# First version of a hand-synchronised five-engine kernel: layernorm, 16-head attention with shared keys and values, and a top-2 expert layer over eight batches

A Trainium2 kernel in raw Bass, reviewed for correctness before it was run.

## The reference

~~~python
import numpy as np
import jax
import jax.numpy as jnp
def _softmax(x, axis=-1):
    return jax.nn.softmax(x, axis=axis)
def _gelu(x):
    return jax.nn.gelu(x, approximate=True)
def _silu(x):
    return jax.nn.silu(x)
def _sigmoid(x):
    return jax.nn.sigmoid(x)
def _layernorm(x, axis=-1, eps=1e-05):
    m = jnp.mean(x, axis=axis, keepdims=True)
    v = jnp.var(x, axis=axis, keepdims=True)
    return (x - m) / jnp.sqrt(v + eps)
def _scatter_add(tgt, idx, src, axis=0):
    return tgt.at[idx].add(src)
def _segment_sum(src, seg, n):
    return jax.ops.segment_sum(src, seg, n)
kernel_name = 'mk_prb_d1_jaxref_r8_934f95'
def setup_inputs(seed: int=0):
    np.random.seed(seed)
    _w = jnp.asarray
    def _L0_attn_setup():
        import jax, jax.numpy as jnp
        import numpy as np
        D_MODEL, H, DK, DV = (128, 16, 64, 64)
        key = jax.random.key(seed)
        ks = jax.random.split(key, 9)
        s = lambda fan_in: 1.0 / np.sqrt(fan_in)
        return {'x': jax.random.normal(ks[0], (2, 256, D_MODEL), dtype=jnp.float32), 'Wq': jax.random.uniform(ks[1], (D_MODEL, H * DK), jnp.float32, -s(D_MODEL), s(D_MODEL)), 'bq': jax.random.uniform(ks[2], (H * DK,), jnp.float32, -s(D_MODEL), s(D_MODEL)), 'Wk': jax.random.uniform(ks[3], (D_MODEL, DK), jnp.float32, -s(D_MODEL), s(D_MODEL)), 'bk': jax.random.uniform(ks[4], (DK,), jnp.float32, -s(D_MODEL), s(D_MODEL)), 'Wv': jax.random.uniform(ks[5], (D_MODEL, DV), jnp.float32, -s(D_MODEL), s(D_MODEL)), 'bv': jax.random.uniform(ks[6], (DV,), jnp.float32, -s(D_MODEL), s(D_MODEL)), 'Wo': jax.random.uniform(ks[7], (H * DV, D_MODEL), jnp.float32, -s(H * DV), s(H * DV)), 'bo': jax.random.uniform(ks[8], (D_MODEL,), jnp.float32, -s(H * DV), s(H * DV))}
    _L0_attn_in = _L0_attn_setup()
    def _L0_ffn_setup():
        import jax, jax.numpy as jnp
        import numpy as np
        TOP_K = 2
        EPS = 1e-10
        key = jax.random.key(seed)
        k1, k2, k3, k4 = jax.random.split(key, 4)
        B, S, H, E = (4, 256, 128, 8)
        tokens = jax.random.normal(k1, (B, S, H), dtype=jnp.float32)
        router_w = jax.random.normal(k2, (E, H), dtype=jnp.float32) * (1.0 / np.sqrt(H))
        router_b = jax.random.normal(k3, (E,), dtype=jnp.float32) * 0.01
        expert_weights = jax.random.normal(k4, (E, H, H), dtype=jnp.float32) * (1.0 / np.sqrt(H))
        return {'tokens': tokens, 'router_w': router_w, 'router_b': router_b, 'expert_weights': expert_weights}
    _L0_ffn_in = _L0_ffn_setup()
    _d = {'L0_attn_x': _L0_attn_in['x'], 'L0_attn_Wq': _L0_attn_in['Wq'], 'L0_attn_bq': _L0_attn_in['bq'], 'L0_attn_Wk': _L0_attn_in['Wk'], 'L0_attn_bk': _L0_attn_in['bk'], 'L0_attn_Wv': _L0_attn_in['Wv'], 'L0_attn_bv': _L0_attn_in['bv'], 'L0_attn_Wo': _L0_attn_in['Wo'], 'L0_attn_bo': _L0_attn_in['bo'], 'L0_ffn_router_w': _L0_ffn_in['router_w'], 'L0_ffn_router_b': _L0_ffn_in['router_b'], 'L0_ffn_expert_weights': _L0_ffn_in['expert_weights']}
    _x0 = _d['L0_attn_x']
    _d['L0_attn_x'] = jax.random.normal(jax.random.fold_in(jax.random.key(seed), 1), (8, 512, 128), dtype=_x0.dtype)
    del _x0
    return _d
def reference(L0_attn_x, L0_attn_Wq, L0_attn_bq, L0_attn_Wk, L0_attn_bk, L0_attn_Wv, L0_attn_bv, L0_attn_Wo, L0_attn_bo, L0_ffn_router_w, L0_ffn_router_b, L0_ffn_expert_weights):
    def _L0_attn_ref(x, Wq, bq, Wk, bk, Wv, bv, Wo, bo):
        import jax, jax.numpy as jnp
        import numpy as np
        D_MODEL, H, DK, DV = (128, 16, 64, 64)
        B, S, _ = x.shape
        q = (x @ Wq + bq).reshape(B, S, H, DK)
        k = x @ Wk + bk
        v = x @ Wv + bv
        scores = jnp.einsum('bshd,btd->bhst', q, k) / np.sqrt(DK).astype(x.dtype)
        w = jax.nn.softmax(scores, axis=-1)
        out = jnp.einsum('bhst,btd->bshd', w, v).reshape(B, S, H * DV)
        return out @ Wo + bo
    def _L0_ffn_ref(tokens, router_w, router_b, expert_weights):
        import jax, jax.numpy as jnp
        import numpy as np
        TOP_K = 2
        EPS = 1e-10
        B, S, H = tokens.shape
        E = expert_weights.shape[0]
        logits = jnp.einsum('bsh,eh->bse', tokens, router_w) + router_b
        probs = jax.nn.softmax(logits, axis=-1)
        top_p, top_i = jax.lax.top_k(probs, TOP_K)
        w = top_p / (jnp.sum(top_p, axis=-1, keepdims=True) + EPS)
        x = tokens.reshape(-1, H)
        idx = top_i.reshape(-1, TOP_K)
        wf = w.reshape(-1, TOP_K)
        y_all = jnp.einsum('nh,ehd->ned', x, expert_weights)
        y_k = jnp.take_along_axis(y_all, idx[:, :, None], axis=1)
        out = jnp.einsum('nk,nkh->nh', wf, y_k)
        acc = jnp.clip(jnp.sum(wf, axis=-1), EPS, None)
        out = (out / acc[:, None]).reshape(B, S, H)
        scale = 1.0 + jnp.sum(w, axis=-1, keepdims=True) * EPS
        return out * scale
    x = L0_attn_x
    xn = _layernorm(x, axis=-1)
    x = x + _L0_attn_ref(xn, L0_attn_Wq, L0_attn_bq, L0_attn_Wk, L0_attn_bk, L0_attn_Wv, L0_attn_bv, L0_attn_Wo, L0_attn_bo) + _L0_ffn_ref(xn, L0_ffn_router_w, L0_ffn_router_b, L0_ffn_expert_weights)
    return x
_drawn_inputs = setup_inputs
def setup_inputs(seed=0):
    import zlib
    import numpy as np
    out = dict(_drawn_inputs(seed))
    spreads = {}
    factors = {'L0_attn_Wq': 6.265,
     'L0_attn_bq': 8.0,
     'L0_attn_Wk': 6.35,
     'L0_attn_bk': 64.0,
     'L0_attn_Wv': 3.809,
     'L0_attn_bo': 3.744,
     'L0_attn_bv': 2.719}
    for name, (base, spread) in spreads.items():
        noise = np.random.default_rng([zlib.crc32(name.encode()), seed]).standard_normal(out[name].shape)
        drawn = base * np.exp(spread * noise) if base else spread * noise
        out[name] = jnp.asarray(drawn.astype(out[name].dtype))
    for name, factor in factors.items():
        out[name] = (out[name] * factor).astype(out[name].dtype)
    return out
~~~

## The kernel

A first version; none has passed the check yet.

The kernel computes layernorm, multi-query softmax attention and a top-2 mixture of experts in one pass, and adds both branches to the residual held in `x_sb`. Precision comes from splitting operands into high and low parts, in F32R for projections and scores and in F16 for exponentials and values. The row maximum is folded into the score matmul through a row of ones in `k_lo_even`/`k_lo_odd`. Each engine runs its own software-pipelined stream of per-head slots, with the first and last batch peeled off a `Fori` loop, and semaphores alone order the engines.

~~~python
from contextlib import ExitStack
import concourse.bass as bass
from concourse import mybir
F32 = mybir.dt.float32
F32R = mybir.dt.float32r
F16 = mybir.dt.float16
ALU = mybir.AluOpType
ACT = mybir.ActivationFunctionType
AX = mybir.AxisListType
P = 128
B, S, D = 8, 512, 128
H, DK = 16, 64
EXPERTS = 8
T = S // P
PAIRS = H // 2
UNITS = B * H
HALF = EXPERTS // 2
VW = 2 * DK + 1
VS = VW + 1
LN_EPS = 1e-5
MOE_EPS = 1e-10
EXP_TOP = 8.0
LN_EXP_TOP = 2.0794415416798357
VALUE_TOP = 1024.0
SCALE = float(DK) ** -0.5
GATE_STEPS = 30
KK0 = 0
VV0 = KK0 + 2 * DK
RT0 = VV0 + 2 * DK
WQ0 = RT0 + EXPERTS
WE0 = WQ0 + H * DK
WCOLS = WE0 + EXPERTS * D
BQ0, BK0, BV0, BO0 = 0, PAIRS, PAIRS + 1, PAIRS + 2
RB0 = BO0 + 1
RANK0 = RB0 + EXPERTS
CCOLS = RANK0 + EXPERTS
def live(b, h, ahead):
    return not isinstance(b, int) or 0 <= H * b + h + ahead < UNITS
def build(nc, x, weights, wo, columns, out):
    ctx = ExitStack()
    with ctx:
        def sb(name, shape, dt):
            return ctx.enter_context(nc.sbuf_tensor(name, shape, dt))
        def ps(name, shape, dt=F32):
            return ctx.enter_context(nc.psum_tensor(name, shape, dt))
        def sem(name):
            return ctx.enter_context(nc.semaphore(name))
        w_raw = sb("w_raw", [P, WCOLS], F32)
        w_hi = sb("w_hi", [P, WCOLS], F32R)
        w_lo = sb("w_lo", [P, WCOLS], F32R)
        wo_sb = sb("wo_sb", [P, PAIRS * D], F32)
        cols = sb("cols", [P, CCOLS], F32)
        ident = sb("ident", [P, P], F32)
        exp_bias = sb("exp_bias", [P, 1], F32)
        x_sb = sb("x_sb", [P, B * T * D], F32)
        stats = sb("stats", [P, B * T, 6], F32)
        moments = sb("moments", [P, B * T * 2], F32)
        mean_all = sb("mean_all", [P, B * T], F32)
        var_eps = sb("var_eps", [P, B * T], F32)
        std = sb("std", [P, B * T], F32)
        rstd0 = sb("rstd0", [P, B * T], F32)
        newton = sb("newton", [P, 2, B * T], F32)
        rstd = sb("rstd", [P, B * T], F32)
        xn = sb("xn", [P, T, D], F32)
        xt_hi = sb("xt_hi", [P, S], F32R)
        xt_lo = sb("xt_lo", [P, S], F32R)
        k_hi_next = sb("k_hi_next", [P, S], F32R)
        k_lo_next = sb("k_lo_next", [P, S], F32R)
        k_hi = sb("k_hi", [P, S], F32R)
        k_lo_even = sb("k_lo_even", [P, S], F32R)
        k_lo_odd = sb("k_lo_odd", [P, S], F32R)
        v_t = sb("v_t", [P, S], F32)
        v_absmax = sb("v_absmax", [P, 1], F32)
        v_unit_next = sb("v_unit_next", [P, 1], F32)
        v_unit = sb("v_unit", [P, 1], F32)
        v_scale = sb("v_scale", [P, 1], F32)
        v_scaled = sb("v_scaled", [P, S], F32)
        v_next = sb("v_next", [P, T * VS], F16)
        v_cur = sb("v_cur", [P, T * VS], F16)
        q_even = sb("q_even", [P, 4, S], F32R)
        q_odd = sb("q_odd", [P, 4, S], F32R)
        q_lo = sb("q_lo", [P, 2, S], F32R)
        q_full_even = sb("q_full_even", [P, 4, S], F32R)
        q_full_odd = sb("q_full_odd", [P, 4, S], F32R)
        neg_max = sb("neg_max", [P, 4, T], F32)
        shift_rows = sb("shift_rows", [T, 2, P], F32R)
        e_hi = sb("e_hi", [P, 4, T, S], F16)
        e_lo = sb("e_lo", [P, 4, T, S], F16)
        e_full = sb("e_full", [P, T, S], F32)
        recip = sb("recip", [P, 2, T], F32)
        o_parts = sb("o_parts", [P, 2, T, 2 * DK], F32)
        o_pair = sb("o_pair", [P, 2, T, 2 * DK], F32)
        o_t = sb("o_t", [P, PAIRS, S], F32)
        attn_t = sb("attn_t", [P, S], F32)
        logits = sb("logits", [P, 2, T, EXPERTS], F32)
        probs = sb("probs", [P, 3, T, EXPERTS], F32)
        onehot = sb("onehot", [P, 2, T, EXPERTS], F32)
        rank = sb("rank", [P, T, EXPERTS], F32)
        small = sb("small", [P, 24, T], F32)
        gate_parts = sb("gate_parts", [P, 2, T, EXPERTS], F32)
        gates = sb("gates", [P, T, EXPERTS], F32)
        score_ps = ps("score_ps", [P, 2, S])
        max_ps = ps("max_ps", [P, 2, S])
        pv_ps = ps("pv_ps", [P, 2, S])
        work_ps = ps("work_ps", [P, S])
        shift_ps = ps("shift_ps", [P, S])
        cols_in, w_in, wo_in = sem("cols_in"), sem("w_in"), sem("wo_in")
        x_in = [sem(f"x_in{i}") for i in range(B)]
        consts_set, ident_set = sem("consts_set"), sem("ident_set")
        w_hi_set, w_lo_set = sem("w_hi_set"), sem("w_lo_set")
        var_set, std_set, ln_step, rstd_set = sem("var_set"), sem("std_set"), sem("ln_step"), sem("rstd_set")
        xn_set, xt_up, xt_hi_set, xt_lo_set = sem("xn_set"), sem("xt_up"), sem("xt_hi_set"), sem("xt_lo_set")
        k_up, k_hi_next_set, k_lo_next_set = sem("k_up"), sem("k_hi_next_set"), sem("k_lo_next_set")
        k_hi_set, k_lo_set = sem("k_hi_set"), sem("k_lo_set")
        v_up, v_t_set, v_step, v_scaled_set = sem("v_up"), sem("v_t_set"), sem("v_step"), sem("v_scaled_set")
        vt_up, v_hi_set, v_next_set, v_cur_set = sem("vt_up"), sem("v_hi_set"), sem("v_next_set"), sem("v_cur_set")
        v_unit_set = sem("v_unit_set")
        router_up, logits_set, shifted_set, exp_logits_set, gate_step = (
            sem("router_up"), sem("logits_set"), sem("shifted_set"), sem("exp_logits_set"), sem("gate_step"))
        gates_set = sem("gates_set")
        experts_up, experts_step = sem("experts_up"), sem("experts_step")
        q_up, q_hi_set, q_lo_set = sem("q_up"), sem("q_hi_set"), sem("q_lo_set")
        q_full_in = [sem("q_full_in0"), sem("q_full_in1")]
        max_up, max_set = sem("max_up"), sem("max_set")
        shift_up, shift_row_set = sem("shift_up"), sem("shift_row_set")
        shift_in = [sem("shift_in0"), sem("shift_in1")]
        scores_up, exp_set, e_lo_set = sem("scores_up"), sem("exp_set"), sem("e_lo_set")
        pv_up, recip_set, o_parts_set, o_pair_set = sem("pv_up"), sem("recip_set"), sem("o_parts_set"), sem("o_pair_set")
        ot_up, ot_set = sem("ot_up"), sem("ot_set")
        wo_up, attn_set, final_up, final_set = sem("wo_up"), sem("attn_set"), sem("final_up"), sem("final_set")
        stored = sem("stored")
        def over_batches(eng, body):
            body(0)
            with eng.Fori(1, B - 1) as b:
                body(b)
            body(B - 1)
        block = ctx.enter_context(nc.Block())
        @block.sync
        def _(sp):
            sp.dma_start(x_sb[:, 0:T * D].rearrange("p (t d) -> p t d", t=T),
                         x[0].rearrange("(t p) d -> p t d", p=P)).then_inc(x_in[0], 16)
            sp.dma_start(cols[:, :], columns).then_inc(cols_in, 16)
            sp.dma_start(w_raw[:, :], weights).then_inc(w_in, 16)
            for i in range(1, B):
                sp.dma_start(x_sb[:, i * T * D:(i + 1) * T * D].rearrange("p (t d) -> p t d", t=T),
                             x[i].rearrange("(t p) d -> p t d", p=P)).then_inc(x_in[i], 16)
            sp.dma_start(wo_sb[:, :], wo).then_inc(wo_in, 16)
            def send_queries(j, p):
                n, m = p % 4, p % 2
                sp.wait_ge(q_hi_set, j * 2 + 2)
                sp.wait_ge(q_lo_set, j + 1)
                for dst, src in ((q_full_even[0:DK, n, :], q_even[0:DK, n, :]),
                                 (q_full_even[DK:P, n, :], q_lo[0:DK, m, :]),
                                 (q_full_odd[0:DK, n, :], q_lo[DK:P, m, :]),
                                 (q_full_odd[DK:P, n, :], q_odd[DK:P, n, :])):
                    sp.dma_start(dst.bitcast(F32), src.bitcast(F32)).then_inc(q_full_in[m], 16)
            def send_shift(u, h):
                n = (h // 2) % 4
                sp.wait_ge(shift_row_set, u + 1)
                row = q_even[DK:DK + 1, n, :] if h % 2 == 0 else q_odd[0:1, n, :]
                sp.dma_start(row.bitcast(F32), shift_rows[:, h % 2, :].bitcast(F32)).then_inc(shift_in[h % 2], 16)
            def store(b):
                sp.wait_ge(final_set, b + 1)
                sp.dma_start(out[bass.ds(b, 1)].rearrange("b (t p) d -> p (b t) d", p=P),
                             x_sb[:, bass.ds(b * (T * D), T * D)].rearrange("p (t d) -> p t d", t=T)).then_inc(stored, 16)
            send_queries(0, 0)
            send_queries(1, 1)
            send_shift(0, 0)
            def body(b):
                for h in range(H):
                    if h == 6 and live(b, h, -H):
                        store(b - 1)
                    if live(b, h, 1):
                        send_shift(b * H + h + 1, h + 1)
                    if h % 2 == 0 and live(b, h, 4):
                        send_queries(b * PAIRS + h // 2 + 2, h // 2 + 2)
            over_batches(sp, body)
            store(B - 1)
            sp.wait_ge(stored, 16 * B)
        @block.gpsimd
        def _(pool):
            nc.gpsimd.memset(ident[:, :], 0.0).then_inc(consts_set, 1)
            pool.wait_ge(consts_set, 1)
            nc.gpsimd.affine_select(out=ident[:, :], in_=ident[:, :], compare_op=ALU.not_equal, fill=1.0,
                                    base=0, pattern=[[-1, P]], channel_multiplier=1).then_inc(ident_set, 1)
            nc.gpsimd.memset(exp_bias[:, :], LN_EXP_TOP).then_inc(consts_set, 1)
            nc.gpsimd.memset(k_lo_even[DK:P, :].bitcast(F32), 0.0).then_inc(consts_set, 1)
            nc.gpsimd.memset(k_lo_odd[0:DK, :].bitcast(F32), 0.0).then_inc(consts_set, 1)
            pool.wait_ge(consts_set, 4)
            nc.gpsimd.memset(k_lo_even[DK:DK + 1, :].bitcast(F32), 1.0).then_inc(consts_set, 1)
            nc.gpsimd.memset(k_lo_odd[0:1, :].bitcast(F32), 1.0).then_inc(consts_set, 1)
            nc.gpsimd.memset(v_next[:, :], 1.0).then_inc(consts_set, 1)
            def low_exponentials(u, h, tt):
                pool.wait_ge(exp_set, u * T + (tt + 1))
                nc.gpsimd.tensor_tensor(e_lo[:, h % 4, tt, :], e_full[:, tt, :], e_hi[:, h % 4, tt, :],
                                        ALU.subtract).then_inc(e_lo_set, 1)
            def add_parts(u, h, bank):
                pool.wait_ge(o_parts_set, u * 2 + (bank + 1))
                tiles = slice(2 * bank, 2 * bank + 2)
                head = slice((h % 2) * DK, (h % 2) * DK + DK)
                nc.gpsimd.tensor_tensor(o_pair[:, (h // 2) % 2, tiles, head], o_parts[:, h % 2, tiles, 0:DK],
                                        o_parts[:, h % 2, tiles, DK:2 * DK], ALU.add).then_inc(o_pair_set, 1)
            def slot(b, h):
                u = b * H + h
                if live(b, h, -3):
                    add_parts(u - 3, h - 3, 1)
                for tt in range(T):
                    if live(b, h, 0):
                        low_exponentials(u, h, tt)
                    if tt == 1 and live(b, h, -2):
                        add_parts(u - 2, h - 2, 0)
            def body(b):
                for h in range(H):
                    slot(b, h)
            over_batches(pool, body)
            for h in range(H, H + 3):
                slot(B - 1, h)
        @block.scalar
        def _(act):
            act.wait_ge(w_in, 16)
            nc.scalar.activation(w_hi[:, 0:WE0], w_raw[:, 0:WE0], ACT.Copy).then_inc(w_hi_set, 1)
            nc.scalar.activation(w_hi[:, WE0:], w_raw[:, WE0:], ACT.Copy).then_inc(w_hi_set, 1)
            act.wait_ge(var_set, 1)
            nc.scalar.activation(std[:, :], var_eps[:, :], ACT.Sqrt).then_inc(std_set, 1)
            def xt_high(b):
                act.wait_ge(xt_up, b + 1)
                nc.scalar.activation(xt_hi[:, :], work_ps[:, :], ACT.Copy).then_inc(xt_hi_set, 1)
            def k_high(b):
                act.wait_ge(k_up, b + 1)
                nc.scalar.activation(k_hi_next[:, :], work_ps[:, :], ACT.Identity,
                                     bias=cols[:, BK0:BK0 + 1]).then_inc(k_hi_next_set, 1)
            def k_current(b):
                if live(b, 0, -H):
                    act.wait_ge(scores_up, b * (H * T))
                act.wait_ge(k_hi_next_set, b + 1)
                nc.scalar.activation(k_hi[:, :], k_hi_next[:, :].bitcast(F32), ACT.Copy).then_inc(k_hi_set, 1)
            def v_transposed(b):
                act.wait_ge(v_up, b + 1)
                nc.scalar.activation(v_t[:, :], work_ps[:, :], ACT.Identity,
                                     bias=cols[:, BV0:BV0 + 1]).then_inc(v_t_set, 1)
            def v_high(b):
                act.wait_ge(vt_up, b + 1)
                nc.scalar.activation(v_next[:, :].rearrange("p (t c) -> p t c", t=T)[:, :, 0:DK],
                                     work_ps[:, :].rearrange("p (t c) -> p t c", t=T)[:, :, 0:DK],
                                     ACT.Copy).then_inc(v_hi_set, 1)
            def v_unit_current(b):
                nc.scalar.activation(v_unit[:, :], v_unit_next[:, :], ACT.Copy).then_inc(v_unit_set, 1)
            def exp_logits(b):
                act.wait_ge(shifted_set, b + 1)
                nc.scalar.activation(probs[:, 0, :, :], logits[:, 1, :, :], ACT.Exp).then_inc(exp_logits_set, 1)
            def q_high(j, p):
                act.wait_ge(q_up, j + 1)
                for dst in (q_even, q_odd):
                    nc.scalar.activation(dst[:, p % 4, :], work_ps[:, :], ACT.Identity,
                                         bias=cols[:, BQ0 + p % PAIRS:BQ0 + p % PAIRS + 1]).then_inc(q_hi_set, 1)
            def exponentials(u, h, tt):
                act.wait_ge(scores_up, u * T + (tt + 1))
                nc.scalar.activation(e_hi[:, h % 4, tt, :], score_ps[:, tt % 2, :], ACT.Exp,
                                     bias=exp_bias[:, :], scale=SCALE)
                if not (isinstance(u, int) and u == 0):
                    act.wait_ge(e_lo_set, u * T + (tt - T + 1))
                nc.scalar.activation(e_full[:, tt, :], score_ps[:, tt % 2, :], ACT.Exp,
                                     bias=exp_bias[:, :], scale=SCALE).then_inc(exp_set, 1)
            def out_transposed(j, p):
                act.wait_ge(ot_up, j + 1)
                nc.scalar.activation(o_t[:, p % PAIRS, :], work_ps[:, :], ACT.Copy,
                                     scale=v_unit[:, 0:1]).then_inc(ot_set, 1)
            def attention_out(b):
                act.wait_ge(wo_up, b + 1)
                nc.scalar.activation(attn_t[:, :], work_ps[:, :], ACT.Identity,
                                     bias=cols[:, BO0:BO0 + 1]).then_inc(attn_set, 1)
            act.wait_ge(cols_in, 16)
            act.wait_ge(consts_set, 7)
            xt_high(0)
            k_high(0)
            v_transposed(0)
            v_high(0)
            exp_logits(0)
            q_high(0, 0)
            q_high(1, 1)
            def slot(b, h):
                u = b * H + h
                if h == 0:
                    k_current(b)
                for tt in range(T):
                    if live(b, h, 0):
                        exponentials(u, h, tt)
                    if tt == 0:
                        if h == 4 and live(b, h, -H):
                            attention_out(b - 1)
                        if h == 4 and live(b, h, 0):
                            act.wait_ge(ot_up, b * PAIRS)
                            v_unit_current(b)
                            act.wait_ge(v_unit_set, b + 1)
                        if h == 13 and live(b, h, H):
                            v_transposed(b + 1)
                        if h == 14 and live(b, h, H):
                            v_high(b + 1)
                    if tt == 2:
                        if h % 2 == 0 and live(b, h, 4):
                            q_high(b * PAIRS + h // 2 + 2, h // 2 + 2)
                        if h % 2 == 1 and live(b, h, -5):
                            out_transposed(b * PAIRS + (h - 5) // 2, (h - 5) // 2)
                    if tt == 3:
                        if h == 11 and live(b, h, H):
                            xt_high(b + 1)
                        if h == 12 and live(b, h, H):
                            k_high(b + 1)
                        if h == 15 and live(b, h, H):
                            exp_logits(b + 1)
            def body(b):
                for h in range(H):
                    slot(b, h)
            over_batches(act, body)
            for h in range(H, H + 4):
                slot(B - 1, h)
            attention_out(B - 1)
        @block.tensor
        def _(pe):
            reader = [None]
            def work_bank(next_reader, value):
                if reader[0] is not None:
                    pe.wait_ge(*reader[0])
                reader[0] = (next_reader, value)
            def product(dst, stationary, moving, sem_):
                (s_hi, s_lo), (m_hi, m_lo) = stationary, moving
                nc.tensor.matmul(dst, s_hi, m_hi, start=True, stop=False)
                nc.tensor.matmul(dst, s_hi, m_lo, start=False, stop=False)
                last = nc.tensor.matmul(dst, s_lo, m_hi, start=False, stop=True)
                if sem_ is not None:
                    last.then_inc(sem_, 1)
            def weight(a, n):
                return w_hi[:, a:a + n], w_lo[:, a:a + n]
            def tokens(a, n):
                return xt_hi[:, a:a + n], xt_lo[:, a:a + n]
            def transpose_xn(b):
                work_bank(xt_lo_set, b + 1)
                pe.wait_ge(xn_set, b + 1)
                for t in range(T):
                    last = nc.tensor.transpose(work_ps[:, t * P:(t + 1) * P], xn[:, t, :], ident[:, :])
                last.then_inc(xt_up, 1)
            def project_k(b):
                work_bank(k_lo_next_set, b + 1)
                pe.wait_ge(xt_hi_set, b + 1)
                pe.wait_ge(xt_lo_set, b + 1)
                product(work_ps[:, :], weight(KK0, 2 * DK), tokens(0, S), k_up)
            def project_v(b):
                work_bank(v_t_set, b + 1)
                product(work_ps[:, :], weight(VV0, 2 * DK), tokens(0, S), v_up)
            def transpose_v(b):
                work_bank(v_next_set, b + 1)
                pe.wait_ge(v_scaled_set, b + 1)
                for t in range(T):
                    last = nc.tensor.transpose(work_ps[:, t * P:(t + 1) * P], v_scaled[:, t * P:(t + 1) * P],
                                               ident[:, :])
                last.then_inc(vt_up, 1)
            def route(b):
                work_bank(logits_set, b + 1)
                for t in range(T):
                    product(work_ps[:, t * EXPERTS:(t + 1) * EXPERTS], tokens(t * P, P), weight(RT0, EXPERTS),
                            router_up if t == T - 1 else None)
            def project_q(j, p, b_next):
                work_bank(q_lo_set, j + 1)
                if p % PAIRS == 0:
                    pe.wait_ge(xt_hi_set, b_next + 1)
                    pe.wait_ge(xt_lo_set, b_next + 1)
                product(work_ps[:, :], weight(WQ0 + (p % PAIRS) * P, P), tokens(0, S), q_up)
            def experts(b, item):
                t, half = item // 2, item % 2
                work_bank(experts_step, (b * (2 * T) + (item + 1)) * HALF)
                product(work_ps[:, :], tokens(t * P, P), weight(WE0 + half * S, S), experts_up)
            def maxima(u, h, st):
                j2 = (h // 2) % 2
                if st == 0:
                    pe.wait_ge(q_full_in[j2], q_full_value(u, h))
                if not (isinstance(u, int) and u * T + st < 2):
                    pe.wait_ge(max_set, u * T + (st - 1))
                q = q_full_even if h % 2 == 0 else q_full_odd
                k = k_hi_next if h % H < 2 else k_hi
                nc.tensor.matmul(max_ps[:, st % 2, :], q[:, (h // 2) % 4, st * P:(st + 1) * P], k[:, :],
                                 start=True, stop=True).then_inc(max_up, 1)
            def q_full_value(u, h):
                if isinstance(u, int):
                    return 64 * (u // 4 + 1)
                return (u - h % 4) * 16 + 64
            def shift_row(u, h):
                pe.wait_ge(max_set, u * T + T)
                nc.tensor.transpose(shift_ps[0:T, 0:P], neg_max[:, h % 4, :], ident[:, :]).then_inc(shift_up, 1)
            def scores(u, h, tt):
                if tt == 0:
                    pe.wait_ge(shift_in[h % 2], (u - h % 2) * 8 + 16)
                if not (isinstance(u, int) and u * T + tt < 2):
                    pe.wait_ge(exp_set, u * T + (tt - 1))
                n, keys = (h // 2) % 4, slice(tt * P, (tt + 1) * P)
                full, high, low = ((q_full_even, q_even, k_lo_even) if h % 2 == 0 else (q_full_odd, q_odd, k_lo_odd))
                nc.tensor.matmul(score_ps[:, tt % 2, :], k_hi[:, keys], full[:, n, :], start=True, stop=False)
                nc.tensor.matmul(score_ps[:, tt % 2, :], low[:, keys], high[:, n, :],
                                 start=False, stop=True).then_inc(scores_up, 1)
            def weighted_values(u, h, st):
                bank = st // 2
                if st == 0:
                    pe.wait_ge(e_lo_set, u * T + T)
                if st % 2 == 0 and not (isinstance(u, int) and u == 0):
                    pe.wait_ge(o_parts_set, u * 2 + (bank - 1))
                dst = pv_ps[:, bank, (st % 2) * VS:(st % 2) * VS + VW]
                for tt in range(T):
                    for e in (e_hi, e_lo):
                        last = nc.tensor.matmul(dst, e[:, h % 4, tt, st * P:(st + 1) * P],
                                                v_cur[:, tt * VS:tt * VS + VW],
                                                start=(tt == 0 and e is e_hi), stop=(tt == T - 1 and e is e_lo))
                if st % 2 == 1:
                    last.then_inc(pv_up, 1)
            def transpose_out(j, p):
                work_bank(ot_set, j + 1)
                pe.wait_ge(o_pair_set, j * 4 + 4)
                for t in range(T):
                    last = nc.tensor.transpose(work_ps[:, t * P:(t + 1) * P], o_pair[:, p % 2, t, :], ident[:, :])
                last.then_inc(ot_up, 1)
            def project_out(b):
                work_bank(attn_set, b + 1)
                pe.wait_ge(ot_set, (b + 1) * PAIRS)
                for p in range(PAIRS):
                    last = nc.tensor.matmul(work_ps[:, :], wo_sb[:, p * D:(p + 1) * D], o_t[:, p, :],
                                            start=(p == 0), stop=(p == PAIRS - 1))
                last.then_inc(wo_up, 1)
            def transpose_final(b):
                work_bank(final_set, b + 1)
                pe.wait_ge(attn_set, b + 1)
                for t in range(T):
                    last = nc.tensor.transpose(work_ps[:, t * P:(t + 1) * P], attn_t[:, t * P:(t + 1) * P],
                                               ident[:, :])
                last.then_inc(final_up, 1)
            pe.wait_ge(ident_set, 1)
            transpose_xn(0)
            pe.wait_ge(w_hi_set, 2)
            pe.wait_ge(w_lo_set, 2)
            project_k(0)
            project_v(0)
            transpose_v(0)
            route(0)
            project_q(0, 0, 0)
            project_q(1, 1, 0)
            pe.wait_ge(k_hi_next_set, 1)
            for u in (0, 1):
                for st in range(T):
                    maxima(u, u, st)
            shift_row(0, 0)
            def slot(b, h):
                u = b * H + h
                if h == 0:
                    if live(b, h, -2):
                        weighted_values(u - 2, h - 2, 0)
                    pe.wait_ge(k_hi_set, b + 1)
                    pe.wait_ge(k_lo_set, b + 1)
                if h == 2 and live(b, h, 0):
                    pe.wait_ge(v_cur_set, b + 1)
                if h == 14 and live(b, h, 2):
                    pe.wait_ge(k_hi_next_set, b + 2)
                for tt in range(T):
                    if live(b, h, 0):
                        scores(u, h, tt)
                    if live(b, h, -2) and not (h == 0 and tt == 0):
                        weighted_values(u - 2, h - 2, tt)
                    if live(b, h, 2):
                        maxima(u + 2, h + 2, tt)
                    if tt == 0:
                        if h == 4 and live(b, h, -H):
                            pe.wait_ge(wo_in, 16)
                            project_out(b - 1)
                        if h == 5 and live(b, h, -H):
                            transpose_final(b - 1)
                        if h == 13 and live(b, h, H):
                            project_v(b + 1)
                        if h == 14 and live(b, h, H):
                            transpose_v(b + 1)
                    if tt == 1 and live(b, h, 1):
                        shift_row(u + 1, h + 1)
                    if tt == 2:
                        if h % 2 == 0 and live(b, h, 4):
                            project_q(b * PAIRS + h // 2 + 2, h // 2 + 2, b + 1)
                        if h % 2 == 1 and live(b, h, -5):
                            transpose_out(b * PAIRS + (h - 5) // 2, (h - 5) // 2)
                    if tt == 3:
                        if 1 <= h <= EXPERTS and live(b, h, 0):
                            experts(b, h - 1)
                        if h == 11 and live(b, h, H):
                            transpose_xn(b + 1)
                        if h == 12 and live(b, h, H):
                            project_k(b + 1)
                        if h == 14 and live(b, h, H):
                            route(b + 1)
            def body(b):
                reader[0] = (logits_set, b + 1)
                if isinstance(b, int) and b == 0:
                    reader[0] = (q_lo_set, 2)
                for h in range(H):
                    slot(b, h)
            over_batches(pe, body)
            for h in range(H, H + 4):
                slot(B - 1, h)
            project_out(B - 1)
            transpose_final(B - 1)
        @block.vector
        def _(dve):
            gate = [0, 0]
            def step(ins):
                gate[1] += 1
                ins.then_inc(gate_step, 1)
                dve.wait_ge(gate_step, gate[0] * GATE_STEPS + gate[1])
            def wide(a):
                return a.rearrange("p (t o) -> p t o", o=1).broadcast_to([P, T, EXPERTS])
            for i in range(B):
                dve.wait_ge(x_in[i], 16)
                for t in range(T):
                    n = i * T + t
                    nc.vector.bn_stats(stats[:, n, :], x_sb[:, n * D:(n + 1) * D]).then_inc(ln_step, 1)
            for n in range(B * T):
                dve.wait_ge(ln_step, n + 1)
                nc.vector.bn_aggr(moments[:, 2 * n:2 * n + 2], stats[:, n, :]).then_inc(ln_step, 1)
            steps = 2 * B * T
            dve.wait_ge(ln_step, steps)
            pairs = moments[:, :].rearrange("p (n c) -> p n c", c=2)
            nc.vector.tensor_copy(mean_all[:, :], pairs[:, :, 0]).then_inc(ln_step, 1)
            nc.vector.tensor_scalar(var_eps[:, :], pairs[:, :, 1], LN_EPS, None, ALU.add).then_inc(var_set, 1)
            dve.wait_ge(w_hi_set, 1)
            nc.vector.tensor_tensor(w_lo[:, 0:WE0], w_raw[:, 0:WE0], w_hi[:, 0:WE0].bitcast(F32),
                                    ALU.subtract).then_inc(w_lo_set, 1)
            dve.wait_ge(w_hi_set, 2)
            nc.vector.tensor_tensor(w_lo[:, WE0:], w_raw[:, WE0:], w_hi[:, WE0:].bitcast(F32),
                                    ALU.subtract).then_inc(w_lo_set, 1)
            dve.wait_ge(std_set, 1)
            nc.vector.reciprocal(rstd0[:, :], std[:, :]).then_inc(ln_step, 1)
            dve.wait_ge(ln_step, steps + 2)
            nc.vector.tensor_tensor(newton[:, 0, :], rstd0[:, :], rstd0[:, :], ALU.mult).then_inc(ln_step, 1)
            dve.wait_ge(ln_step, steps + 3)
            nc.vector.scalar_tensor_tensor(out=newton[:, 1, :], in0=newton[:, 0, :], scalar=-0.5, in1=var_eps[:, :],
                                           op0=ALU.mult, op1=ALU.mult).then_inc(ln_step, 1)
            dve.wait_ge(ln_step, steps + 4)
            nc.vector.scalar_tensor_tensor(out=rstd[:, :], in0=newton[:, 1, :], scalar=1.5, in1=rstd0[:, :],
                                           op0=ALU.add, op1=ALU.mult).then_inc(rstd_set, 1)
            dve.wait_ge(rstd_set, 1)
            dve.wait_ge(cols_in, 16)
            dve.wait_ge(consts_set, 7)
            for t in range(T):
                nc.vector.tensor_copy(rank[:, t, :], cols[:, RANK0:RANK0 + EXPERTS]).then_inc(ln_step, 1)
            dve.wait_ge(ln_step, steps + 4 + T)
            def normalise(b):
                for t in range(T):
                    n = b * T + t
                    last = nc.vector.tensor_scalar(xn[:, t, :], x_sb[:, bass.ds(n * D, D)], mean_all[:, bass.ds(n, 1)],
                                                   rstd[:, bass.ds(n, 1)], ALU.subtract, ALU.mult)
                last.then_inc(xn_set, 1)
            def xt_low(b):
                dve.wait_ge(xt_hi_set, b + 1)
                nc.vector.tensor_tensor(xt_lo[:, :], work_ps[:, :], xt_hi[:, :].bitcast(F32),
                                        ALU.subtract).then_inc(xt_lo_set, 1)
            def k_low(b):
                dve.wait_ge(k_hi_next_set, b + 1)
                nc.vector.scalar_tensor_tensor(out=k_lo_next[:, :], in0=work_ps[:, :], scalar=cols[:, BK0:BK0 + 1],
                                               in1=k_hi_next[:, :].bitcast(F32), op0=ALU.add,
                                               op1=ALU.subtract).then_inc(k_lo_next_set, 1)
            def k_current(b):
                if live(b, 0, -H):
                    dve.wait_ge(scores_up, b * (H * T))
                dve.wait_ge(k_lo_next_set, b + 1)
                nc.vector.tensor_copy(k_lo_even[0:DK, :], k_lo_next[0:DK, :].bitcast(F32))
                nc.vector.tensor_copy(k_lo_odd[DK:P, :], k_lo_next[DK:P, :].bitcast(F32)).then_inc(k_lo_set, 1)
            def scale_v(b):
                dve.wait_ge(v_t_set, b + 1)
                nc.vector.tensor_reduce(v_absmax[:, :], v_t[:, :], AX.X, ALU.max,
                                        apply_absolute_value=True).then_inc(v_step, 1)
                dve.wait_ge(v_step, b * 3 + 1)
                nc.vector.tensor_scalar(v_unit_next[:, :], v_absmax[:, :], 1e-30, 1.0 / VALUE_TOP, ALU.max,
                                        ALU.mult).then_inc(v_step, 1)
                dve.wait_ge(v_step, b * 3 + 2)
                nc.vector.reciprocal(v_scale[:, :], v_unit_next[:, :]).then_inc(v_step, 1)
                dve.wait_ge(v_step, b * 3 + 3)
                nc.vector.tensor_scalar(v_scaled[:, :], v_t[:, :], v_scale[:, 0:1], None,
                                        ALU.mult).then_inc(v_scaled_set, 1)
            def v_low(b):
                dve.wait_ge(v_hi_set, b + 1)
                nxt = v_next[:, :].rearrange("p (t c) -> p t c", t=T)
                nc.vector.tensor_tensor(nxt[:, :, DK:2 * DK],
                                        work_ps[:, :].rearrange("p (t c) -> p t c", t=T)[:, :, 0:DK],
                                        nxt[:, :, 0:DK], ALU.subtract).then_inc(v_next_set, 1)
            def v_current(b):
                if live(b, 0, -H):
                    dve.wait_ge(pv_up, b * (2 * H))
                nc.vector.tensor_copy(v_cur[:, :], v_next[:, :]).then_inc(v_cur_set, 1)
            def shift_logits(b):
                dve.wait_ge(router_up, b + 1)
                bias = cols[:, RB0:RB0 + EXPERTS].rearrange("p (o e) -> p o e", o=1).broadcast_to([P, T, EXPERTS])
                nc.vector.tensor_tensor(logits[:, 0, :, :],
                                        work_ps[:, 0:T * EXPERTS].rearrange("p (t e) -> p t e", t=T),
                                        bias, ALU.add).then_inc(logits_set, 1)
                dve.wait_ge(logits_set, b + 1)
                gate[:] = b, 0
                step(nc.vector.tensor_reduce(small[:, 0, :], logits[:, 0, :, :], AX.X, ALU.max))
                nc.vector.tensor_tensor(logits[:, 1, :, :], logits[:, 0, :, :], wide(small[:, 0, :]),
                                        ALU.subtract).then_inc(shifted_set, 1)
            def choose(n, source, weight_row):
                step(nc.vector.tensor_reduce(weight_row, source, AX.X, ALU.max))
                step(nc.vector.tensor_tensor(gate_parts[:, 0, :, :], source, wide(weight_row), ALU.is_equal))
                step(nc.vector.tensor_tensor(gate_parts[:, 1, :, :], gate_parts[:, 0, :, :], rank[:, :, :], ALU.mult))
                step(nc.vector.tensor_reduce(small[:, 1, :], gate_parts[:, 1, :, :], AX.X, ALU.max))
                step(nc.vector.tensor_tensor(onehot[:, n, :, :], rank[:, :, :], wide(small[:, 1, :]), ALU.is_equal))
            def make_gates(b):
                dve.wait_ge(exp_logits_set, b + 1)
                gate[0] = b
                row = lambda i: small[:, i, :]
                tt_, ts = nc.vector.tensor_tensor, nc.vector.tensor_scalar
                step(nc.vector.tensor_reduce(row(2), probs[:, 0, :, :], AX.X, ALU.add))
                step(nc.vector.reciprocal(row(3), row(2)))
                step(tt_(probs[:, 1, :, :], probs[:, 0, :, :], wide(row(3)), ALU.mult))
                choose(0, probs[:, 1, :, :], row(4))
                step(nc.vector.scalar_tensor_tensor(out=probs[:, 2, :, :], in0=onehot[:, 0, :, :], scalar=-2.0,
                                                    in1=probs[:, 1, :, :], op0=ALU.mult, op1=ALU.add))
                choose(1, probs[:, 2, :, :], row(5))
                step(tt_(row(6), row(4), row(5), ALU.add))
                step(ts(row(7), row(6), MOE_EPS, None, ALU.add))
                step(nc.vector.reciprocal(row(8), row(7)))
                step(tt_(row(9), row(4), row(8), ALU.mult))
                step(tt_(row(10), row(5), row(8), ALU.mult))
                step(tt_(row(11), row(9), row(10), ALU.add))
                step(ts(row(12), row(11), MOE_EPS, None, ALU.max))
                step(nc.vector.reciprocal(row(13), row(12)))
                step(ts(row(14), row(11), MOE_EPS, 1.0, ALU.mult, ALU.add))
                step(tt_(row(15), row(13), row(14), ALU.mult))
                step(tt_(row(16), row(9), row(15), ALU.mult))
                step(tt_(row(17), row(10), row(15), ALU.mult))
                step(tt_(gate_parts[:, 0, :, :], onehot[:, 0, :, :], wide(row(16)), ALU.mult))
                step(tt_(gate_parts[:, 1, :, :], onehot[:, 1, :, :], wide(row(17)), ALU.mult))
                gate_count = gate[1] + 1
                assert gate_count == GATE_STEPS, gate_count
                step(tt_(gates[:, :, :], gate_parts[:, 0, :, :], gate_parts[:, 1, :, :], ALU.add))
            def experts(b, item):
                t, half = item // 2, item % 2
                dve.wait_ge(experts_up, b * (2 * T) + (item + 1))
                acc = x_sb[:, bass.ds((b * T + t) * D, D)]
                for e in range(HALF):
                    done = (b * (2 * T) + item) * HALF + e
                    if not (isinstance(done, int) and done == 0):
                        dve.wait_ge(experts_step, done)
                    nc.vector.scalar_tensor_tensor(
                        out=acc, in0=work_ps[:, e * D:(e + 1) * D],
                        scalar=gates[:, t, half * HALF + e:half * HALF + e + 1],
                        in1=acc, op0=ALU.mult, op1=ALU.add).then_inc(experts_step, 1)
            def q_low(j, p):
                dve.wait_ge(q_hi_set, j * 2 + 2)
                nc.vector.scalar_tensor_tensor(out=q_lo[:, p % 2, :], in0=work_ps[:, :],
                                               scalar=cols[:, BQ0 + p % PAIRS:BQ0 + p % PAIRS + 1],
                                               in1=q_even[:, p % 4, :].bitcast(F32), op0=ALU.add,
                                               op1=ALU.subtract).then_inc(q_lo_set, 1)
            def maxima(u, h, st):
                dve.wait_ge(max_up, u * T + (st + 1))
                nc.vector.tensor_reduce(neg_max[:, h % 4, st:st + 1], max_ps[:, st % 2, :], AX.X, ALU.max,
                                        negate=True).then_inc(max_set, 1)
            def shift_row(u, h):
                dve.wait_ge(shift_up, u + 1)
                nc.vector.tensor_copy(shift_rows[:, h % 2, :], shift_ps[0:T, 0:P]).then_inc(shift_row_set, 1)
            def normalise_out(u, h, bank):
                dve.wait_ge(pv_up, u * 2 + (bank + 1))
                src = pv_ps[:, bank, 0:2 * VS].rearrange("p (t c) -> p t c", t=2)
                tiles = slice(2 * bank, 2 * bank + 2)
                r = recip[:, h % 2, tiles]
                nc.vector.reciprocal(r.rearrange("p (t o) -> p t o", o=1), src[:, :, 2 * DK:VW]).then_inc(recip_set, 1)
                dve.wait_ge(recip_set, u * 2 + (bank + 1))
                if not (isinstance(u, int) and u < 2):
                    dve.wait_ge(o_pair_set, u * 2 + (bank - 3))
                nc.vector.tensor_tensor(o_parts[:, h % 2, tiles, :], src[:, :, 0:2 * DK],
                                        r.rearrange("p (t o) -> p t o", o=1).broadcast_to([P, 2, 2 * DK]),
                                        ALU.mult).then_inc(o_parts_set, 1)
            def final(b):
                dve.wait_ge(final_up, b + 1)
                acc = x_sb[:, bass.ds(b * (T * D), T * D)]
                nc.vector.tensor_tensor(acc, work_ps[:, :], acc, ALU.add).then_inc(final_set, 1)
            normalise(0)
            xt_low(0)
            k_low(0)
            scale_v(0)
            v_low(0)
            shift_logits(0)
            make_gates(0)
            q_low(0, 0)
            q_low(1, 1)
            for u in (0, 1):
                for st in range(T):
                    maxima(u, u, st)
            shift_row(0, 0)
            def slot(b, h):
                u = b * H + h
                if h == 0:
                    k_current(b)
                if h == 2 and live(b, h, 0):
                    v_current(b)
                if live(b, h, -3):
                    normalise_out(u - 3, h - 3, 1)
                for tt in range(T):
                    if live(b, h, 2):
                        maxima(u + 2, h + 2, tt)
                    if tt == 0:
                        if live(b, h, -2):
                            normalise_out(u - 2, h - 2, 0)
                        if h == 5 and live(b, h, -H):
                            final(b - 1)
                        if h == 13 and live(b, h, H):
                            scale_v(b + 1)
                        if h == 14 and live(b, h, H):
                            v_low(b + 1)
                    if tt == 1 and live(b, h, 1):
                        shift_row(u + 1, h + 1)
                    if tt == 2 and h % 2 == 0 and live(b, h, 4):
                        q_low(b * PAIRS + h // 2 + 2, h // 2 + 2)
                    if tt == 3:
                        if 1 <= h <= EXPERTS and live(b, h, 0):
                            experts(b, h - 1)
                        if h == 9 and live(b, h, H):
                            normalise(b + 1)
                        if h == 11 and live(b, h, H):
                            xt_low(b + 1)
                        if h == 12 and live(b, h, H):
                            k_low(b + 1)
                        if h == 14 and live(b, h, H):
                            shift_logits(b + 1)
                        if h == 15 and live(b, h, H):
                            make_gates(b + 1)
            def body(b):
                for h in range(H):
                    slot(b, h)
            over_batches(dve, body)
            for h in range(H, H + 4):
                slot(B - 1, h)
            final(B - 1)
_OUT = (B, S, D)
def kernel(**inputs):
    import numpy as np
    import concourse.bacc as bacc
    from concourse.bass_utils import run_bass_kernel_spmd
    g = {k.removeprefix("L0_attn_").removeprefix("L0_ffn_"): np.asarray(v) for k, v in inputs.items()}
    weights = np.concatenate([g["Wk"], g["Wk"], g["Wv"], g["Wv"], g["router_w"].T, g["Wq"],
                              g["expert_weights"].transpose(1, 0, 2).reshape(D, EXPERTS * D)], axis=1)
    wo = g["Wo"].reshape(PAIRS, P, D).transpose(1, 0, 2).reshape(P, PAIRS * D)
    columns = np.concatenate([
        g["bq"].reshape(PAIRS, P).T, np.tile(g["bk"], 2)[:, None], np.tile(g["bv"], 2)[:, None], g["bo"][:, None],
        np.broadcast_to(g["router_b"], (P, EXPERTS)),
        np.broadcast_to(np.arange(EXPERTS, 0, -1, dtype=np.float32), (P, EXPERTS))], axis=1)
    arrays = {"x": g["x"], "weights": weights, "wo": wo, "columns": columns}
    arrays = {n: np.ascontiguousarray(a) for n, a in arrays.items()}
    nc = bacc.Bacc("TRN2", target_bir_lowering=False, num_devices=1)
    args = [nc.dram_tensor(f"in_{n}", a.shape, F32, kind="ExternalInput").ap() for n, a in arrays.items()]
    args.append(nc.dram_tensor("out_0", _OUT, F32, kind="ExternalOutput").ap())
    build(nc, *args)
    r = run_bass_kernel_spmd(nc, [{f"in_{n}": a for n, a in arrays.items()}], core_ids=[0])
    return r.results[0]["out_0"]
~~~

## The check

The check is the build for the chip, then a run in the instruction-level simulator with its race detector on. The run must end, and the outputs must be finite and agree with the reference within bounds. The ways it can end:

A. it passes
B. a data race: two accesses to the same memory (SBUF, PSUM or DRAM) that nothing orders, a PSUM bank conflict among them
C. a semaphore race: a wait that different increments can meet, or an increment or clear that is not ordered with a wait and can change what the wait sees
D. deadlock or hang: instructions wait on each other for ever, whether the build finds the cycle, the simulator stops, or the run times out
E. NaN or inf turns up in an output or on the way
F. wrong values: finite, but they differ from the reference by more than the check allows
G. a read of memory that was never written or still holds another tile's data, or an access out of bounds
H. the build refuses the kernel: no space, an operand or instruction that the hardware rules do not allow, or a check of the builder such as low-precision accumulation
I. the chip stops the program with an error

## The review, before the run

**Shared `work_ps` bank (highest risk).** Every user goes through `work_bank`, which waits for the previous user's last reader. Where ACT and DVE both read, DVE waits for ACT first (`xt_hi_set`, `k_hi_next_set`, `v_hi_set`, `q_hi_set`), so the two do not meet in the bank.

The doubtful spot is `reader[0] = (logits_set, b + 1)` at the head of `body`. The last user in the previous batch is not `route` (slot 14, tt 3) but `transpose_out` in slot 15, tt 2, whose reader signals `ot_set`. That wait is skipped before `project_q` in slot 0, tt 2.

Another edge covers it. PE waits `k_hi_set` ≥ b+1 at h == 0, and ACT issues `k_current(b)` after slot 15's `out_transposed`. ACT completes in order, so the read is finished.

**Scores and exponentials.**
- `scores` waits `exp_set` ≥ 4u+tt-1, which is the exponential two tiles back. This matches two banks, and the increment sits on the second read.
- `e_full` waits `e_lo_set` ≥ 4(u-1)+tt+1, which is correct for one buffer per tt.
- `e_hi`/`e_lo` rotate over four units. Unit u-4 is consumed in PE slot h-2, before the scores that release the overwrite.

**Weighted values.**
- `pv_up` rises twice per unit. `o_parts_set` ≥ 2u+bank-1 protects the bank, and `o_pair_set` ≥ 2u+bank-3 protects `o_parts`.
- The two groups in one bank run one after the other, so the second `start` clears only written bits. The Trainium skill's PSUM page says the data stays.
- `o_pair[p%2]` is rewritten two pairs later, behind a `pv_up` that PE issues after `transpose_out`.

**Query and shift DMAs.**
- Each pair adds 4×16 = 64, and `(u - h % 4) * 16 + 64` agrees. Pair j+2 is projected only after PE has waited for pair j, so no later increment can meet an earlier wait.
- `shift_in` gives 16(u//2)+16, also correct.
- The shift DMA overwrites row 64 of `q_even`, which `q_low` reads. `send_queries` has already waited on `q_lo_set`.
- `shift_ps` reuse is ordered by `shift_in` before the next transpose.

**Batch hand-over.**
- `k_hi` and `k_lo` wait for `scores_up` ≥ 64b. Maxima for the next batch's heads 0 and 1 use `k_hi_next`.
- `v_cur` waits for `pv_up` ≥ 32b. `v_current` has no direct wait on `v_next_set`, but PE waits on it before `project_q`, and DVE then waits on `q_hi_set`.
- `v_unit` changes in slot 4, between pair 7 of the old batch (slot 3) and pair 0 of the new one (slot 5).

**Same-engine reads after writes.** The Trainium skill's VectorE page warns that these need a semaphore. `step`, `ln_step` (64, 66, 67, 68, 72 among its values), `v_step`, `recip_set` and `experts_step` supply most of them. Gate steps count to 30: one in `shift_logits`, 29 in `make_gates`.

**Deadlock.** DVE's `normalise_out(u-2, 0)` in tt 0 needs PE's tt 1. That PE work needs, among other things, the previous unit's exponentials and maxima. Prologue, peeled batches and the drain to h = 19 close their counts; `stored` reaches 128.

**Space and initial data.** PSUM is exactly eight banks. SBUF is near 177 KiB per partition. The zero and one rows of `k_lo_*` and the ones column of `v_next` are set before use (`consts_set` ≥ 7).

**Numerics.** The shift is one rounded value per query and cancels in the softmax. Exponentials stay near 8 and scaled values near 1024, both safe in F16. Weight columns, head pairing and gate algebra match the reference.

**Least trust.** Builder rules carry the remaining doubt:
- the shift DMA pairs a [1, 512] destination with a [4, 128] source;
- `mean_all[:, bass.ds(n, 1)]` is a pointer scalar at a register offset;
- F32R matmul operands are filled through F32 bitcasts.

Element counts agree in the first case and the bits are rounded in the third; none is clearly illegal.

Chances: A 60%, B 7%, C 2%, D 4%, E 2%, F 6%, G 2%, H 16%, I 1%.

Forecast: A

## The result

The version failed with a data race.

~~~text
RaceCondition: Serialization hazard (Pool instruction with Q7 core 4 writing SBUF partitions 64-79 then Pool instruction with Q7 core 0 writing SBUF partitions 64-79): the earlier instruction is Pool instruction #8 and engine Pool is only synchronized with Pool instructions through #5 when the current instruction issues; two Q7 cores both reading, or both writing, the same 16 SBUF partitions at the same time can corrupt data and hang the Pool engine (seen on trn2 hardware). Make the Pool engine wait for the earlier instruction's completion before it issues the current one.
Earlier instruction:
I-422 :  PL Memset out=[dt.float32@exp_bias_set:[[1, 128], [1, 1]]] mode=Const constant=1074075026  update:S[consts_set]++1
Current instruction:
I-423 :  PL Memset out=[dt.float32@k_lo_even_set+32768:[[512, 64], [1, 512]]] mode=Const constant=0  update:S[consts_set]++1
~~~

## The repair

A later version passed the same check. Against the failing version:

~~~diff
--- before.py
+++ after.py
@@ -145,10 +145,12 @@
                 sp.dma_start(x_sb[:, i * T * D:(i + 1) * T * D].rearrange("p (t d) -> p t d", t=T),
                              x[i].rearrange("(t p) d -> p t d", p=P)).then_inc(x_in[i], 16)
             sp.dma_start(wo_sb[:, :], wo).then_inc(wo_in, 16)
+            def value(v):
+                return v if isinstance(v, int) else sp.snap(v)
             def send_queries(j, p):
                 n, m = p % 4, p % 2
-                sp.wait_ge(q_hi_set, j * 2 + 2)
-                sp.wait_ge(q_lo_set, j + 1)
+                lows = value(j + 1)
+                sp.wait_ge(q_lo_set, lows)
                 for dst, src in ((q_full_even[0:DK, n, :], q_even[0:DK, n, :]),
                                  (q_full_even[DK:P, n, :], q_lo[0:DK, m, :]),
                                  (q_full_odd[0:DK, n, :], q_lo[DK:P, m, :]),
@@ -156,13 +158,15 @@
                     sp.dma_start(dst.bitcast(F32), src.bitcast(F32)).then_inc(q_full_in[m], 16)
             def send_shift(u, h):
                 n = (h // 2) % 4
-                sp.wait_ge(shift_row_set, u + 1)
+                made = value(u + 1)
+                sp.wait_ge(shift_row_set, made)
                 row = q_even[DK:DK + 1, n, :] if h % 2 == 0 else q_odd[0:1, n, :]
                 sp.dma_start(row.bitcast(F32), shift_rows[:, h % 2, :].bitcast(F32)).then_inc(shift_in[h % 2], 16)
             def store(b):
-                sp.wait_ge(final_set, b + 1)
-                sp.dma_start(out[bass.ds(b, 1)].rearrange("b (t p) d -> p (b t) d", p=P),
-                             x_sb[:, bass.ds(b * (T * D), T * D)].rearrange("p (t d) -> p t d", t=T)).then_inc(stored, 16)
+                made, batch, column = value(b + 1), value(b), value(b * (T * D))
+                sp.wait_ge(final_set, made)
+                sp.dma_start(out[bass.ds(batch, 1)].rearrange("b (t p) d -> p (b t) d", p=P),
+                             x_sb[:, bass.ds(column, T * D)].rearrange("p (t d) -> p t d", t=T)).then_inc(stored, 16)
             send_queries(0, 0)
             send_queries(1, 1)
             send_shift(0, 0)
@@ -179,17 +183,16 @@
             sp.wait_ge(stored, 16 * B)
         @block.gpsimd
         def _(pool):
-            nc.gpsimd.memset(ident[:, :], 0.0).then_inc(consts_set, 1)
-            pool.wait_ge(consts_set, 1)
+            def constants(*fills):
+                for n, (dst, number) in enumerate(fills):
+                    nc.gpsimd.memset(dst, number).then_inc(consts_set, 1)
+                    pool.wait_ge(consts_set, n + 1)
+            constants((ident[:, :], 0.0), (exp_bias[:, :], LN_EXP_TOP),
+                      (k_lo_even[DK:P, :].bitcast(F32), 0.0), (k_lo_even[DK:DK + 1, :].bitcast(F32), 1.0),
+                      (k_lo_odd[0:DK, :].bitcast(F32), 0.0), (k_lo_odd[0:1, :].bitcast(F32), 1.0),
+                      (v_next[:, :], 1.0))
             nc.gpsimd.affine_select(out=ident[:, :], in_=ident[:, :], compare_op=ALU.not_equal, fill=1.0,
                                     base=0, pattern=[[-1, P]], channel_multiplier=1).then_inc(ident_set, 1)
-            nc.gpsimd.memset(exp_bias[:, :], LN_EXP_TOP).then_inc(consts_set, 1)
-            nc.gpsimd.memset(k_lo_even[DK:P, :].bitcast(F32), 0.0).then_inc(consts_set, 1)
-            nc.gpsimd.memset(k_lo_odd[0:DK, :].bitcast(F32), 0.0).then_inc(consts_set, 1)
-            pool.wait_ge(consts_set, 4)
-            nc.gpsimd.memset(k_lo_even[DK:DK + 1, :].bitcast(F32), 1.0).then_inc(consts_set, 1)
-            nc.gpsimd.memset(k_lo_odd[0:1, :].bitcast(F32), 1.0).then_inc(consts_set, 1)
-            nc.gpsimd.memset(v_next[:, :], 1.0).then_inc(consts_set, 1)
             def low_exponentials(u, h, tt):
                 pool.wait_ge(exp_set, u * T + (tt + 1))
                 nc.gpsimd.tensor_tensor(e_lo[:, h % 4, tt, :], e_full[:, tt, :], e_hi[:, h % 4, tt, :],
~~~

## Which parts matter

Each of these was run through the same check:

- only the part of the repair at lines 148 to 151 (from `def send_queries(j, p):`) of the failing version: failed with a data race, as before
- only the part of the repair at lines 182 to 192 (from `nc.gpsimd.memset(ident[:, :], 0.0).then_inc(consts_set, 1)`) of the failing version: passed the check

## Why

**The fault.** The Pool prologue issues these three fills in a row with no wait between them:

`nc.gpsimd.memset(exp_bias[:, :], LN_EXP_TOP)`
`nc.gpsimd.memset(k_lo_even[DK:P, :].bitcast(F32), 0.0)`
`nc.gpsimd.memset(k_lo_odd[0:DK, :].bitcast(F32), 0.0)`

The message names the first two. I-422 writes `exp_bias` over `[1, 128]`, which is 128 partitions from partition 0. I-423 writes `k_lo_even` at offset 32768, and 32768 / 512 = 64, so it covers 64 partitions from partition 64.

The two tensors share no bytes. They share partitions, and different Q7 cores serve those partitions. A Pool instruction is split among the cores in groups of 16 partitions, counted from the instruction's first partition, as the message shows. In the `exp_bias` fill, which starts at 0, core 4 writes partitions 64-79. In the `k_lo_even` fill, which starts at 64, core 0 writes the same 64-79.

Pool program order does not hold core 0 back. Core 0 can finish its share of `exp_bias` and begin I-423 while core 4 is still writing. The Trainium skill's "GPSIMD Engine Reference" states that a core starts the next instruction when its own share is done, and that nothing in the queue synchronises the cores.

The last Pool wait before these lines is `pool.wait_ge(consts_set, 1)`, which the first memset of `ident` satisfies. The next, `pool.wait_ge(consts_set, 4)`, comes after all three fills. This fits the report that Pool was "only synchronized with Pool instructions through #5" when the earlier instruction is #8.

**A second place of the same form.** After the wait for 4, `k_lo_even[DK:DK + 1, :]` starts at partition 64, so core 0 writes there. `v_next[:, :]` covers all 128 partitions, so core 4 writes 64-79. Nothing waits between the two. By the same rule a wait added only after `exp_bias` should leave this pair open (not run).

**What removes it.** The Pool hunk alone passed the check. Its `constants` helper follows every memset with `pool.wait_ge(consts_set, n + 1)`. The seven fills therefore run one at a time, each complete on all eight cores before the next is issued.

`affine_select` now comes after the wait for 7, so no fill is in flight with it. Every later Pool instruction (`low_exponentials`, `add_parts`) covers 128 partitions from 0, so each core keeps its own group and this clash cannot recur.

The total of `consts_set` is still 7, so the waits for 7 on ACT and DVE keep their meaning. `ident_set` still rises once. This is a cure and not only silence: it adds the completion wait that the message asks for, on the increments of the fills themselves.

**What has nothing to do with it.** The `send_queries` part alone failed with the data race as before. The `snap` calls and the dropped `q_hi_set` wait in the SP block are not needed for this check. The dropped wait was already implied, because `q_low` waits on `q_hi_set` before it raises `q_lo_set`. The `send_shift` and `store` changes have no run of their own, but the Pool part passed without them.

**Not settled.** No run shows which of the seven waits are necessary, or whether moving `affine_select` matters. Two waits, one after the `exp_bias` fill and one before the `v_next` fill, may suffice (not run).

## On a chip

Yes, by the tool message, which says that two cores writing the same 16 partitions at once can corrupt data and hang the Pool engine, as seen on trn2 hardware. The same GPSIMD page supports the missing order between cores, but the harm it describes is a stale read across cores, not this write against write. No chip run of this kernel is shown.

## The review in hindsight

The review missed the fault and gave B 7%. The step nearest the fault is true as written but stops short: "The zero and one rows of `k_lo_*` and the ones column of `v_next` are set before use (`consts_set` ≥ 7)." It checked the fills against their readers on other engines and never against each other.

The section on same-engine hazards named only the Vector engine and listed `step`, `ln_step`, `v_step`, `recip_set` and `experts_step`. The Pool engine's own sequence was left out. The unchecked assumption was that consecutive Pool instructions on different tensors need no order.

Writing down the start partition of each Pool instruction could have raised the question. The first five in code order are 0 (`ident`), 0 (`affine_select`), 0 (`exp_bias`), 64 (`k_lo_even[DK:P, :]`) and 0 (`k_lo_odd[0:DK, :]`). No wait stands between the third and the fourth. The two waits that do exist sit only where bytes overlap: before `affine_select` rewrites `ident`, and before the rows of ones.

A comparison of bytes alone could not find this, since `exp_bias` and `k_lo_even` are disjoint. It takes the split of each instruction among eight unsynchronised cores, counted from its first partition; the message shows that count, while the GPSIMD page gives each core a fixed 16 partitions.

"Least trust" went to builder rules, with H at 16%. The version got past all three items listed there: the failing check stopped on the race, and the Pool-only repair passed with all three forms still in place.

## What to carry to other kernels

List the start partition of every operand of each GpSimd instruction in issue order. Constant fills in a prologue deserve this check, because waits placed only where bytes overlap can miss it. When one such pair is found, look through the rest of the sequence for others before settling on the repair.
